# A change to a kernel

A Trainium2 kernel in Tile for eight cores. Each change is traced through the code before it is run; then its result is given, and at the end why.

## The inputs

From the reference program:

~~~python
kernel_name = 'mk_decoder_preln_d1_seqx_r8_8033e1'
~~~

The reference program's inputs, by name, type and shape, before any split over the cores:

~~~text
x: bfloat16 [8, 256, 128]
ctx_1024: bfloat16 [8, 1601, 128]
fside_BxS2_0: bfloat16 [8, 1601]
L0_attn_WQ_w: bfloat16 [128, 128]
L0_attn_WQ_b: bfloat16 [128]
L0_attn_WK_w: bfloat16 [128, 128]
L0_attn_WK_b: bfloat16 [128]
L0_attn_WV_w: bfloat16 [128, 128]
L0_attn_WV_b: bfloat16 [128]
L0_attn_Wo_w: bfloat16 [128, 128]
L0_attn_Wo_b: bfloat16 [128]
L0_xattn_wq: bfloat16 [128, 128]
L0_xattn_bq: bfloat16 [128]
L0_xattn_wk: bfloat16 [128, 128]
L0_xattn_bk: bfloat16 [128]
L0_xattn_wv: bfloat16 [128, 128]
L0_xattn_bv: bfloat16 [128]
L0_xattn_wo: bfloat16 [128, 128]
L0_xattn_bo: bfloat16 [128]
L0_ffn_gate_w: bfloat16 [8, 128]
L0_ffn_w_gate: bfloat16 [8, 128, 256]
L0_ffn_w_up: bfloat16 [8, 128, 256]
L0_ffn_w_down: bfloat16 [8, 256, 128]
~~~

## The kernel

This version passes the check below.

~~~python
import numpy as np
import ml_dtypes
from concourse import mybir, bass
BF = mybir.dt.bfloat16
F16 = mybir.dt.float16
F32 = mybir.dt.float32
ENG = mybir.EngineType
ALU = mybir.AluOpType
ACT = mybir.ActivationFunctionType
SCALE = float(1.0 / np.sqrt(8.0))
SHIFT = 24.0
NEG = -60000.0
B8 = ("core_a", "core_b", "hbm")
def input_shard_spec():
    return {
        "x": (B8, None, None),
        "ctx_1024": (B8, None, None),
        "fside_BxS2_0": (B8, None),
    }
def _tables():
    d = np.arange(128)
    j = d % 8
    perm = np.zeros((128, 128), np.float32)
    for e in range(128):
        if e % 8 < 4:
            perm[e + 4, e] = -1.0
        else:
            perm[e - 4, e] = 1.0
    eye = np.eye(128, dtype=np.float32)
    freq = 1.0 / 10000.0 ** (2.0 * np.arange(4) / 8.0)
    ang = freq[j % 4][:, None] * np.arange(256)[None, :]
    rowm = (d // 32)[:, None] == np.arange(4)[None, :]
    f32 = np.concatenate([np.cos(ang), np.sin(ang), rowm], 1).astype(np.float32)
    mask = np.where(d[:, None] > d[None, :], NEG, 0.0)
    hm = ((d // 8) % 4)[:, None, None] == np.arange(4)[None, :, None]
    hm = np.broadcast_to(hm, (128, 4, 128)).reshape(128, 512)
    hind = (d // 8)[:, None] == np.arange(16)[None, :]
    bm = d[:, None] == np.arange(16)[None, :]
    f16 = np.concatenate([eye, perm, mask, hm, hind, bm], 1).astype(np.float16)
    return f32, f16, eye.astype(ml_dtypes.bfloat16)
def kernel(tc, ins, outs):
    nc = tc.nc
    out = outs[0]
    V, S, T, G = nc.vector, nc.scalar, nc.tensor, nc.gpsimd
    t32, t16, tbf = _tables()
    d32 = nc.inline_tensor(t32, name="kt32")
    d16 = nc.inline_tensor(t16, name="kt16")
    dbf = nc.inline_tensor(tbf, name="ktbf")
    with (
        tc.sbuf_pool(name="const", bufs=1) as cp,
        tc.sbuf_pool(name="work", bufs=2) as wp,
        tc.sbuf_pool(name="pp", bufs=6) as pp,
        tc.psum_pool(name="ps", bufs=1) as ps,
    ):
        def big():
            return ps.tile([128, 1024], F32, name="big", tag="big", bufs=3)
        def small():
            return ps.tile([128, 512], F32, name="misc", tag="misc", bufs=1)
        def new_acc():
            return ps.tile([128, 512], F32, name="acc", tag="acc", bufs=1)
        ctxm = tc.manual_schedule(engines={ENG.PE, ENG.Activation, ENG.DVE, ENG.Pool, ENG.SP})
        ctxm.__enter__()
        def load(name, src, shape, eng=None, dt=BF):
            t = cp.tile(shape, dt, name=name)
            (eng or nc.sync).dma_start(out=t[:], in_=src)
            return t
        def row(n):
            return ins[n][:].rearrange("(o p) -> o p", o=1)
        def tl(name, shape, dt=F32):
            return cp.tile(shape, dt, name=name)
        tiny = tl("tiny", [128, 2])
        V.memset(tiny[:], 0.0)
        zt = tl("zt", [128, 512], F16)
        G.memset(zt[:], 0.0)
        nhalf = tl("nhalf", [128, 1])
        G.memset(nhalf[:], -0.5)
        S.activation(tiny[:, 1:2], tiny[:, 0:1], ACT.Exp)
        x_sb = tl("x_sb", [128, 2, 128], BF)
        xin = ins["x"][0].rearrange("(c p) d -> p c d", p=128)
        nc.sync.dma_start(out=x_sb[:, 0, :], in_=xin[:, 0, :])
        tb = tl("tb", [128, t16.shape[1]], F16)
        nc.sync.dma_start(out=tb[:, 0:256], in_=d16[:, 0:256])
        WK = load("WK", ins["L0_attn_WK_w"][:, :], [128, 128])
        WQ = load("WQ", ins["L0_attn_WQ_w"][:, :], [128, 128])
        nc.sync.dma_start(out=x_sb[:, 1, :], in_=xin[:, 1, :])
        vecA = tl("vecA", [2, 128], BF)
        nc.sync.dma_start(out=vecA[0:1, :], in_=row("L0_attn_WQ_b"))
        nc.sync.dma_start(out=vecA[1:2, :], in_=row("L0_attn_WK_b"))
        cs = load("cs", d32[:, :], [128, 516], dt=F32)
        WV = load("WV", ins["L0_attn_WV_w"][:, :], [128, 128])
        nc.sync.dma_start(out=tb[:, 256:], in_=d16[:, 256:])
        ctx = ins["ctx_1024"][0]
        ctxn = tl("ctxn", [128, 13, 128], BF)
        nc.sync.dma_start(out=ctxn[:, 0:12, :], in_=ctx[0:1536, :].rearrange("(p t) d -> p t d", t=12))
        IB = load("IB", dbf[:, :], [128, 128])
        vecB = tl("vecB", [4, 128], BF)
        for i, n in enumerate(["L0_attn_WV_b", "L0_xattn_bk", "L0_xattn_bq", "L0_xattn_bv"]):
            nc.sync.dma_start(out=vecB[i : i + 1, :], in_=row(n))
        Wo = load("Wo", ins["L0_attn_Wo_w"][:, :], [128, 128])
        ro1 = load("ro1", row("L0_attn_Wo_b"), [1, 128])
        wk = load("wk", ins["L0_xattn_wk"][:, :], [128, 128])
        wv = load("wv", ins["L0_xattn_wv"][:, :], [128, 128])
        wq = load("wq", ins["L0_xattn_wq"][:, :], [128, 128])
        wo = load("wo", ins["L0_xattn_wo"][:, :], [128, 128])
        ro2 = load("ro2", row("L0_xattn_bo"), [1, 128])
        nc.sync.dma_start(out=ctxn[0:65, 12, :], in_=ctx[1536:1601, :])
        gw = load("gw", ins["L0_ffn_gate_w"][:, :], [8, 128])
        wg = load("wg", ins["L0_ffn_w_gate"].rearrange("e d f -> d e f"), [128, 8, 256])
        wu = load("wu", ins["L0_ffn_w_up"].rearrange("e d f -> d e f"), [128, 8, 256])
        wd = load("wd", ins["L0_ffn_w_down"].rearrange("e (p t) d -> p e t d", t=2), [128, 8, 2, 128])
        I16, PERM, MASK = tb[:, 0:128], tb[:, 128:256], tb[:, 256:384]
        HM3 = tb[:, 384:896].rearrange("p (i q) -> p i q", i=4)
        HIND, BM = tb[:, 896:912], tb[:, 912:928]
        COS, SIN, ROWM = cs[:, 0:256], cs[:, 256:512], cs[:, 512:516]
        def warm(n, cols=512):
            p = big()
            for _ in range(n):
                T.matmul(out=p[:, 0:cols], lhsT=zt[:, 0:128], rhs=zt[:, 0:cols], start=True, stop=True, skip_group_check=True)
        warm(9)
        wl = tl("wl", [128, 14], BF)
        fs = ins["fside_BxS2_0"]
        G.dma_start(out=wl[:, 0:12], in_=fs[0, 0:1536].rearrange("(p t) -> p t", t=12))
        G.dma_start(out=wl[0:64, 12:13], in_=fs[0, 1536:1600].rearrange("(p o) -> p o", o=1))
        etile = tl("etile", [128, 8])
        G.memset(etile[:], float(np.e))
        vself = tl("vself", [128, 2, 16, 10], F16)
        V.memset(vself[:, :, :, 8:10], 1.0)
        nshift = tl("nshift", [128, 1])
        V.memset(nshift[:], -SHIFT)
        ones = tl("ones", [128, 128], BF)
        V.memset(ones[:], 1.0)
        KP = tl("KP", [128, 2, 128], BF)
        K13 = tl("K13", [128, 128], BF)
        VP = tl("VP", [128, 8, 2, 9], BF)
        def ln_stats(src, tag):
            mv = wp.tile([128, 2], F32, name="mv" + tag, tag="mv", bufs=3)
            st = wp.tile([128, 6], F32, name="st" + tag, tag="st")
            V.bn_stats(out=st[:], in_=src)
            V.bn_aggr(out=mv[:], in_=st[:])
            r = wp.tile([128, 1], F32, name="r" + tag, tag="r", bufs=3)
            V.tensor_scalar(out=r[:], in0=mv[:, 1:2], scalar1=1e-5, scalar2=None, op0=ALU.add)
            r2 = wp.tile([128, 1], F32, name="r2" + tag, tag="r2", bufs=3)
            G.tensor_tensor(out=r2[:], in0=r[:], in1=nhalf[:], op=ALU.pow)
            return mv, r2
        def ln_apply(src, mv, r2, tag):
            xn = wp.tile([128, 128], F16, name="xn" + tag, tag="xn")
            V.tensor_scalar(out=xn[:], in0=src, scalar1=mv[:, 0:1], scalar2=r2[:], op0=ALU.subtract, op1=ALU.mult)
            return xn
        def transpose_to(dst, src, eng=None):
            p = ps.tile([128, 128], F16, name="tp", tag="misc", bufs=1)
            T.transpose(out=p[:], in_=src, identity=I16)
            if eng is S:
                S.copy(out=dst, in_=p[:])
            else:
                V.tensor_copy(out=dst, in_=p[:])
        WT = tl("WT", [128, 640], BF)
        xnT = tl("xnT", [128, 256], F16)
        bqk = tl("bqk", [128, 2], BF)
        colB = tl("colB", [128, 4])
        ln = [None, None]
        ln[0] = ln_stats(x_sb[:, 0, :], "a0")
        wt = big()
        T.matmul(out=wt[:, 0:256], lhsT=WK[:], rhs=tb[:, 0:256], start=True, stop=True)
        T.matmul(out=wt[:, 256:512], lhsT=WQ[:], rhs=tb[:, 0:256], start=True, stop=True)
        S.copy(out=WT[:, 0:512], in_=wt[:, 0:512])
        ln[1] = ln_stats(x_sb[:, 1, :], "a1")
        m = small()
        T.matmul(out=m[:, 0:2], lhsT=vecA[0:2, :], rhs=I16[0:2, 0:2], start=True, stop=True)
        xn = [None, None]
        xn[0] = ln_apply(x_sb[:, 0, :], *ln[0], "a0")
        V.tensor_copy(out=bqk[:], in_=m[:, 0:2])
        prs = [None, None]
        def qkv_T(c):
            transpose_to(xnT[:, c * 128 : (c + 1) * 128], xn[c][:])
        def qkv_bias(c):
            pr = prs[c] = big()
            for i, (mat, b) in enumerate([(I16, 1), (I16, 0), (PERM, 1), (PERM, 0)]):
                o = (i // 2) * 512 + (i % 2) * 128
                T.matmul(out=pr[:, o : o + 128], lhsT=mat, rhs=bqk[:, b : b + 1].to_broadcast([128, 128]), start=i % 2 == 0, stop=False, skip_group_check=True)
        def qkv_proj(c):
            pr = prs[c]
            cc = slice(c * 128, (c + 1) * 128)
            for i, w in enumerate([0, 2, 1, 3]):
                o = (i // 2) * 512 + (i % 2) * 128
                T.matmul(out=pr[:, o : o + 128], lhsT=WT[:, w * 128 : (w + 1) * 128], rhs=xnT[:, cc], start=False, stop=True, skip_group_check=True)
        rope = tl("rope", [128, 2, 2, 128], F16)
        Qc = [tl(f"qc{c}", [128, 4, 128], F16) for c in range(2)]
        def qkv_rope(c):
            cc = slice(c * 128, (c + 1) * 128)
            pr = prs[c]
            ta = wp.tile([128, 2, 128], F32, name="ta")
            tb2 = wp.tile([128, 2, 128], F32, name="tb2")
            cb = COS[:, cc].unsqueeze(1).to_broadcast([128, 2, 128])
            sb = SIN[:, cc].unsqueeze(1).to_broadcast([128, 2, 128])
            V.tensor_tensor(out=ta[:], in0=pr[:, 0:256].rearrange("p (i q) -> p i q", i=2), in1=cb, op=ALU.mult)
            V.tensor_tensor(out=tb2[:], in0=pr[:, 512:768].rearrange("p (i q) -> p i q", i=2), in1=sb, op=ALU.mult)
            V.tensor_tensor(out=rope[:, c], in0=ta[:], in1=tb2[:], op=ALU.add)
            V.tensor_tensor(out=Qc[c][:], in0=rope[:, c, 1, :].unsqueeze(1).to_broadcast([128, 4, 128]), in1=HM3, op=ALU.mult)
        def qkv_v(c):
            vp = small()
            T.matmul(out=vp[:, 0:128], lhsT=xnT[:, c * 128 : (c + 1) * 128], rhs=WT[:, 512:640], start=True, stop=True)
            S.copy(out=vself[:, c, :, 0:8], in_=vp[:, 0:128].rearrange("p (h j) -> p h j", h=16))
        def s_mask(sc):
            for u in range(2):
                T.matmul(out=sc[:, u * 512 : (u + 1) * 512], lhsT=I16, rhs=MASK.unsqueeze(1).to_broadcast([128, 4, 128]), start=True, stop=False)
        def s_scores(sc, c, kt, half):
            for u in range(2):
                r = slice(64 * half + 32 * u, 64 * half + 32 * u + 32)
                T.matmul(out=sc[:, u * 512 : (u + 1) * 512], lhsT=rope[r, kt, 0, :], rhs=Qc[c][r].rearrange("p i q -> p (i q)"), start=kt != c, stop=True)
        def s_exp(sc):
            P = pp.tile([128, 1024], BF, name="P", tag="P")
            S.activation(P[:], sc[:], ACT.Exp, scale=SCALE, bias=nshift[:])
            return P
        def s_av(acc, P, kt, half, first):
            for hh in range(8):
                h = half * 8 + hh
                T.matmul(out=acc[:, h * 10 : h * 10 + 10], lhsT=P[:, hh * 128 : (hh + 1) * 128], rhs=vself[:, kt, h, :], start=first and hh == 0, stop=True, skip_group_check=True)
        xb = tl("xb", [128, 2, 128])
        bo2 = tl("bo2", [128, 128])
        WoT = tl("WoT", [128, 128], BF)
        x1 = tl("x1", [128, 2, 128])
        x2 = tl("x2", [128, 2, 128])
        xb2 = tl("xb2", [128, 2, 128])
        y = tl("y", [128, 2, 128], BF)
        QX = [tl(f"qx{c}", [128, 4, 128], F16) for c in range(2)]
        QU = [tl(f"qu{c}", [128, 128], F16) for c in range(2)]
        okt = tl("okt", [128, 4, 2, 16])
        def fin(acc, w, base, wT, dst, tag, k):
            st = {}
            def f1():
                r = wp.tile([128, 16], F32, name="rc" + tag, tag="rc")
                a3 = acc[:, 0 : 16 * w].rearrange("p (h j) -> p h j", h=16)
                V.reciprocal(out=r[:], in_=a3[:, :, 8])
                at = st["at"] = wp.tile([128, 16, 8], F16, name="at" + tag, tag="at")
                V.tensor_tensor(out=at[:], in0=a3[:, :, 0:8], in1=r[:].unsqueeze(2).to_broadcast([128, 16, 8]), op=ALU.mult)
                st["r"] = r
            def f2():
                st["aT"] = wp.tile([128, 128], F16, name="aT" + tag, tag="aT")
                transpose_to(st["aT"][:], st["at"][:].rearrange("p h j -> p (h j)"))
            def f3():
                o = small()
                T.matmul(out=o[:, 0:128], lhsT=st["aT"][:], rhs=wT, start=True, stop=True)
                V.tensor_tensor(out=dst, in0=base, in1=o[:, 0:128], op=ALU.add)
            return [f1, f2, f3]
        def to_q(c):
            st = {}
            def q1():
                st["ln"] = ln_stats(x1[:, c, :], f"b{c}")
            def q2():
                st["xn"] = ln_apply(x1[:, c, :], *st["ln"], f"b{c}")
            def xb_():
                G.tensor_tensor(out=xb2[:, c, :], in0=x1[:, c, :], in1=bo2[:], op=ALU.add)
            def q3():
                st["xT"] = wp.tile([128, 128], F16, name="x1T", tag="x1T")
                transpose_to(st["xT"][:], st["xn"][:])
            def q4():
                q = small()
                T.matmul(out=q[:, 0:128], lhsT=wq[:], rhs=st["xT"][:], start=True, stop=True)
                V.tensor_scalar(out=QU[c][:], in0=q[:, 0:128], scalar1=colB[:, 2:3], scalar2=None, op0=ALU.add)
                V.tensor_tensor(out=QX[c][:], in0=QU[c][:].unsqueeze(1).to_broadcast([128, 4, 128]), in1=HM3, op=ALU.mult)
            return [q1, q2, q3, q4, xb_]
        ctxT = tl("ctxT", [128, 14, 128], BF)
        KTr = tl("KTr", [128, 14, 128], BF)
        KTM = tl("KTM", [128, 4, 1536], BF)
        VX = tl("VX", [128, 12, 16, 9], BF)
        V13 = tl("V13", [128, 16, 9], BF)
        wf = tl("wf", [128, 14])
        gwT = tl("gwT", [128, 8], BF)
        def kv(b, ev=None):
            cT = ctxT[:, b * 4 : b * 4 + 4, :].rearrange("p t k -> p (t k)")
            kr = KTr[:, b * 4 : b * 4 + 4, :].rearrange("p t k -> p (t k)")
            def k1():
                p = ps.tile([128, 4, 128], BF, name="ctp", tag="misc", bufs=1)
                for t in range(4):
                    T.transpose(out=p[:, t, :], in_=ctxn[:, b * 4 + t, :], identity=IB[:])
                (S.copy if ev is S else V.tensor_copy)(out=ctxT[:, b * 4 : b * 4 + 4, :], in_=p[:])
            def k2():
                p = small()
                T.matmul(out=p[:], lhsT=wk[:], rhs=cT, start=True, stop=True)
                if ev is S:
                    S.activation(kr, p[:], ACT.Identity, bias=colB[:, 1:2])
                else:
                    V.tensor_scalar(out=kr, in0=p[:], scalar1=colB[:, 1:2], scalar2=None, op0=ALU.add)
            def km(g, eng):
                def f():
                    o = KTM[:, g, b * 512 : (b + 1) * 512]
                    if eng is V:
                        V.tensor_scalar(out=o, in0=kr, scalar1=ROWM[:, g : g + 1], scalar2=None, op0=ALU.mult)
                    else:
                        G.tensor_scalar(out=o, in0=kr, scalar1=ROWM[:, g : g + 1], scalar2=1.0, op0=ALU.mult, op1=ALU.mult)
                return f
            def k3():
                p = small()
                for t in range(4):
                    T.matmul(out=p[:, t * 128 : (t + 1) * 128], lhsT=ctxT[:, b * 4 + t, :], rhs=wv[:], start=True, stop=True, skip_group_check=True)
                V.tensor_tensor(
                    out=VX[:, b * 4 : b * 4 + 4, :, 0:8], in0=p[:].rearrange("p (t h j) -> p t h j", t=4, h=16),
                    in1=wf[:, b * 4 : b * 4 + 4].unsqueeze(2).unsqueeze(3).to_broadcast([128, 4, 16, 8]), op=ALU.mult,
                )
            return k1, k2, km, k3
        def kv_tail():
            st = {}
            def t1():
                p = ps.tile([128, 128], BF, name="ctp2", tag="misc", bufs=1)
                T.transpose(out=p[:, 0:65], in_=ctxn[0:65, 12, :], identity=IB[0:65, 0:65])
                V.tensor_copy(out=ctxT[:, 12, :].rearrange("p (s k) -> p s k", s=2), in_=p[:, 0:64].unsqueeze(1).to_broadcast([128, 2, 64]))
                V.tensor_copy(out=ctxT[:, 13, :], in_=p[:, 64:65].to_broadcast([128, 128]))
            def t2():
                p = small()
                T.matmul(out=p[:, 0:65], lhsT=wk[:], rhs=ctxT[:, 12:14, :].rearrange("p t k -> p (t k)")[:, 64:129], start=True, stop=True)
                V.tensor_scalar(out=KTr[:, 12, 0:65], in0=p[:, 0:65], scalar1=colB[:, 1:2], scalar2=None, op0=ALU.add)
                for pr_ in range(2):
                    for s_ in range(2):
                        g = pr_ + 2 * s_
                        G.tensor_copy(out=KP[32 * g : 32 * g + 32, pr_, 64 * s_ : 64 * s_ + 64], in_=KTr[32 * g : 32 * g + 32, 12, 0:64])
                V.tensor_scalar(out=K13[:, 0:16], in0=HIND, scalar1=KTr[:, 12, 64:65], scalar2=None, op0=ALU.mult)
            def t3():
                p = small()
                for t in (12, 13):
                    T.matmul(out=p[:, (t - 12) * 128 : (t - 11) * 128], lhsT=ctxT[:, t, :], rhs=wv[:], start=True, stop=True, skip_group_check=True)
                T.matmul(out=p[:, 256:264], lhsT=gw[:], rhs=I16[0:8, 0:8], start=True, stop=True, skip_group_check=True)
                p3 = p[:, 0:256].rearrange("p (t h j) -> p t h j", t=2, h=16)
                V.tensor_scalar(out=VP[0:64, :, 0, 0:8], in0=p3[0:64, 0, 0:8, :], scalar1=wf[0:64, 12:13], scalar2=None, op0=ALU.mult)
                V.tensor_scalar(out=VP[64:128, :, 1, 0:8], in0=p3[64:128, 0, 8:16, :], scalar1=wf[64:128, 12:13], scalar2=None, op0=ALU.mult)
                V.scalar_tensor_tensor(out=V13[:, :, 0:8], in0=p3[:, 1, :, :], scalar=wf[:, 13:14], in1=BM.unsqueeze(2).to_broadcast([128, 16, 8]), op0=ALU.mult, op1=ALU.mult)
                V.tensor_copy(out=gwT[:], in_=p[:, 256:264])
            return [t1, t2, t3]
        G.dma_start(out=wl[64:128, 12:13], in_=fs[0, 1536:1600].rearrange("(p o) -> p o", o=1))
        G.dma_start(out=wl[:, 13:14], in_=fs[0:1, 1600:1601].to_broadcast([128, 1]))
        G.memset(KP[:], 0.0)
        G.memset(K13[:], 0.0)
        G.memset(VP[:], 0.0)
        qkv_bias(0)
        qkv_T(0)
        T.matmul(out=wt[:, 512:640], lhsT=WV[:], rhs=I16, start=True, stop=True, skip_group_check=True)
        S.copy(out=WT[:, 512:640], in_=wt[:, 512:640])
        qkv_proj(0)
        xn[1] = ln_apply(x_sb[:, 1, :], *ln[1], "a1")
        qkv_rope(0)
        sc0 = [big(), big()]
        s_mask(sc0[0])
        s_mask(sc0[1])
        qkv_T(1)
        for h in range(2):
            s_scores(sc0[h], 0, 0, h)
        qkv_v(0)
        P0 = [s_exp(sc0[h]) for h in range(2)]
        qkv_bias(1)
        qkv_proj(1)
        qkv_rope(1)
        m = small()
        T.matmul(out=m[:, 0:128], lhsT=Wo[:], rhs=I16, start=True, stop=True)
        V.tensor_copy(out=WoT[:], in_=m[:, 0:128])
        m = small()
        T.matmul(out=m[:, 0:4], lhsT=vecB[0:4, :], rhs=I16[0:4, 0:4], start=True, stop=True)
        V.tensor_copy(out=colB[:], in_=m[:, 0:4])
        V.tensor_scalar(out=wf[:], in0=wl[:], scalar1=1e-20, scalar2=None, op0=ALU.add)
        bvr = tl("bvr", [128, 2, 128], BF)
        G.tensor_tensor(out=bvr[:, 0, :], in0=ones[:], in1=colB[:, 0:1].to_broadcast([128, 128]), op=ALU.mult)
        acc = new_acc()
        s1 = [(0, 0), (0, 1), (1, 0), (1, 1)]
        sc1 = [None] * 4
        P1 = [None] * 4
        def sc_emit(i):
            kt, h = s1[i]
            sc1[i] = big()
            if kt == 1:
                s_mask(sc1[i])
            s_scores(sc1[i], 1, kt, h)
        sc_emit(0)
        s_av(acc, P0[0], 0, 0, True)
        m = small()
        T.matmul(out=m[:, 0:128], lhsT=ones[0:1, :], rhs=ro1[:], start=True, stop=False)
        T.matmul(out=m[:, 0:128], lhsT=bvr[:, 0, :], rhs=WoT[:], start=False, stop=True)
        V.tensor_tensor(out=xb[:], in0=x_sb[:], in1=m[:, 0:128].unsqueeze(1).to_broadcast([128, 2, 128]), op=ALU.add)
        sc_emit(1)
        s_av(acc, P0[1], 0, 1, False)
        P1[0] = s_exp(sc1[0])
        f0 = fin(acc, 10, xb[:, 0, :], WoT[:], x1[:, 0, :], "s0", 0)
        f0[0]()
        sc_emit(2)
        f0[1]()
        P1[1] = s_exp(sc1[1])
        f0[2]()
        qkv_v(1)
        kb0 = kv(0, S)
        G.tensor_tensor(out=bvr[:, 1, :], in0=ones[:], in1=colB[:, 3:4].to_broadcast([128, 128]), op=ALU.mult)
        q0 = to_q(0)
        q0[0]()
        m = small()
        T.matmul(out=m[:, 0:128], lhsT=ones[0:1, :], rhs=ro2[:], start=True, stop=False)
        T.matmul(out=m[:, 0:128], lhsT=bvr[:, 1, :], rhs=wo[:], start=False, stop=True)
        S.copy(out=bo2[:], in_=m[:, 0:128])
        kb0[0]()
        P1[2] = s_exp(sc1[2])
        sc_emit(3)
        q0[1]()
        q0[2]()
        kb0[1]()
        P1[3] = s_exp(sc1[3])
        q0[3]()
        kb0[2](0, V)()
        kb0[2](1, V)()
        kb0[2](2, G)()
        kb0[2](3, G)()
        kb0[3]()
        G.tensor_copy(out=VX[:, :, :, 8], in_=wf[:, 0:12].unsqueeze(2).to_broadcast([128, 12, 16]))
        G.tensor_copy(out=VP[0:64, :, 0, 8], in_=wf[0:64, 12:13].to_broadcast([64, 8]))
        G.tensor_copy(out=VP[64:128, :, 1, 8], in_=wf[64:128, 12:13].to_broadcast([64, 8]))
        q0[4]()
        V.tensor_scalar(out=V13[:, :, 8], in0=BM, scalar1=wf[:, 13:14], scalar2=None, op0=ALU.mult)
        acc = new_acc()
        for i, (kt, h) in enumerate(s1):
            s_av(acc, P1[i], kt, h, i == 0)
        f1 = fin(acc, 10, xb[:, 1, :], WoT[:], x1[:, 1, :], "s1", 1)
        f1[0]()
        accs = [None, None]
        a_first = [True, True]
        def grp_scores(c, lhs):
            q = QX[c][:].rearrange("p i q -> p (i q)")
            sc = big()
            for u in range(2):
                T.matmul(out=sc[:, u * 512 : (u + 1) * 512], lhsT=lhs[u], rhs=q, start=True, stop=True)
            return sc
        def item(c, kind, t=0, half=0):
            if kind == "g":
                lhs = [KTM[:, 2 * half + u, t * 128 : (t + 1) * 128] for u in range(2)]
            else:
                lhs = [KP[:, 0, :], KP[:, 1, :]]
            return (c, kind, t, half, lhs)
        def av(it, P):
            c, kind, t, half, _ = it
            if accs[c] is None:
                accs[c] = new_acc()
            acc = accs[c]
            if kind == "g":
                for hh in range(8):
                    h = half * 8 + hh
                    T.matmul(out=acc[:, h * 9 : h * 9 + 9], lhsT=P[:, hh * 128 : (hh + 1) * 128], rhs=VX[:, t, h, :], start=a_first[c], stop=True, skip_group_check=True)
                    a_first[c] = False
            else:
                a4 = acc[:, 0:144].rearrange("p (s h j) -> p h s j", s=2, h=8)
                for h in range(8):
                    T.matmul(out=a4[:, h, :, :], lhsT=P[:, h * 128 : (h + 1) * 128], rhs=VP[:, h, :, :], start=False, stop=True, skip_group_check=True)
        def odd(c):
            def f():
                sc = small()
                T.matmul(out=sc[:, 0:128], lhsT=K13[:], rhs=QU[c][:], start=True, stop=True)
                P = wp.tile([128, 128], BF, name="P13", tag="P13")
                S.activation(P[:], sc[:, 0:128], ACT.Exp, scale=SCALE)
                odd.P = P
            def g():
                T.matmul(out=accs[c][:, 0:144], lhsT=odd.P[:], rhs=V13[:].rearrange("p h j -> p (h j)"), start=False, stop=True, skip_group_check=True)
            return [f, g]
        def ffn_pieces(c, last):
            st = {}
            def prep1():
                st["ln"] = ln_stats(x2[:, c, :], f"c{c}")
            def prep2():
                st["xn"] = ln_apply(x2[:, c, :], *st["ln"], f"c{c}")
            def prep3():
                xT = st["xT"] = wp.tile([128, 128], F16, name="x3T", tag="x3T")
                transpose_to(xT[:], st["xn"][:])
                st["hT"] = wp.tile([128, 16, 128], BF, name="hT", tag="hT")
                st["th"] = {}
                st["gu"] = {}
            def route1():
                p = small()
                T.matmul(out=p[:, 0:8], lhsT=st["xT"][:], rhs=gwT[:], start=True, stop=True)
                lg = st["lg"] = wp.tile([128, 8], F32, name="lg", tag="lg")
                V.tensor_copy(out=lg[:], in_=p[:, 0:8])
                m8 = st["m8"] = wp.tile([128, 8], F32, name="m8", tag="m8")
                V.max(out=m8[:], in_=lg[:])
                z = wp.tile([128, 8], F32, name="z", tag="z")
                V.tensor_scalar(out=z[:], in0=lg[:], scalar1=m8[:, 0:1], scalar2=None, op0=ALU.subtract)
                ex = st["ex"] = wp.tile([128, 8], F32, name="ex", tag="ex")
                G.tensor_tensor(out=ex[:], in0=etile[:], in1=z[:], op=ALU.pow)
            def route2():
                Z = wp.tile([128, 1], F32, name="Z", tag="Z")
                V.reduce_sum(out=Z[:], in_=st["ex"][:], axis=mybir.AxisListType.X)
                cw = st["cw"] = wp.tile([128, 8], F32, name="cw", tag="cw")
                sm = wp.tile([128, 1], F32, name="sm", tag="sm")
                V.scalar_tensor_tensor(out=cw[:], in0=st["lg"][:], scalar=st["m8"][:, 1:2], in1=st["ex"][:], op0=ALU.is_ge, op1=ALU.mult, accum_out=sm[:])
                V.scalar_tensor_tensor(out=sm[:], in0=Z[:], scalar=1e-20, in1=sm[:], op0=ALU.mult, op1=ALU.add)
                rs = wp.tile([128, 1], F32, name="rs", tag="rs")
                V.reciprocal(out=rs[:], in_=sm[:])
                V.tensor_scalar(out=cw[:], in0=cw[:], scalar1=rs[:], scalar2=1.0 if last else 0.5, op0=ALU.mult, op1=ALU.mult)
            def mm(qd):
                def f():
                    gu = st["gu"][qd] = big()
                    for k in range(4):
                        e, fh = (qd * 4 + k) // 2, k % 2
                        T.matmul(out=gu[:, k * 128 : (k + 1) * 128], lhsT=wg[:, e, fh::2], rhs=st["xT"][:], start=True, stop=True, skip_group_check=True)
                    for k in range(4):
                        e, fh = (qd * 4 + k) // 2, k % 2
                        T.matmul(out=gu[:, 512 + k * 128 : 512 + (k + 1) * 128], lhsT=wu[:, e, fh::2], rhs=st["xT"][:], start=True, stop=True, skip_group_check=True)
                return f
            def act(qd):
                def f():
                    th = st["th"][qd] = wp.tile([128, 512], F32, name="th", tag="th", bufs=4)
                    if last:
                        S.activation(th[:], st["gu"][qd][:, 0:512], ACT.Silu)
                    else:
                        S.activation(th[:], st["gu"][qd][:, 0:512], ACT.Tanh, scale=0.5)
                return f
            def mul(qd):
                def f():
                    th, gu = st["th"][qd], st["gu"][qd]
                    if not last:
                        V.scalar_tensor_tensor(out=th[:], in0=th[:], scalar=1.0, in1=gu[:, 0:512], op0=ALU.add, op1=ALU.mult)
                    V.tensor_tensor(out=st["hT"][:, qd * 4 : qd * 4 + 4, :].rearrange("p k q -> p (k q)"), in0=th[:], in1=gu[:, 512:1024], op=ALU.mult)
                return f
            def down(qd):
                def f():
                    yo = ps.tile([128, 512], F32, name="yo", tag=("misc", "acc")[qd % 2 if last else 0], bufs=1)
                    for e2 in range(2):
                        e = qd * 2 + e2
                        for fh in range(2):
                            T.matmul(out=yo[:, e2 * 128 : (e2 + 1) * 128], lhsT=st["hT"][:, e * 2 + fh, :], rhs=wd[:, e, fh, :], start=fh == 0, stop=fh == 1, skip_group_check=True)
                    st["yo", qd] = yo
                return f
            def comb(qd):
                def f():
                    yo = st["yo", qd]
                    for e2 in range(2):
                        e = qd * 2 + e2
                        cur = st.get(("c", e2), x2[:, c, :] if e2 == 0 else None)
                        dst = wp.tile([128, 128], F32, name="ya", tag=f"ya{e2}")[:]
                        if cur is None:
                            V.tensor_scalar(out=dst, in0=yo[:, e2 * 128 : (e2 + 1) * 128], scalar1=st["cw"][:, e : e + 1], scalar2=None, op0=ALU.mult)
                        else:
                            V.scalar_tensor_tensor(out=dst, in0=yo[:, e2 * 128 : (e2 + 1) * 128], scalar=st["cw"][:, e : e + 1], in1=cur, op0=ALU.mult, op1=ALU.add)
                        st["c", e2] = dst
                    if qd == 3:
                        V.tensor_tensor(out=y[:, c, :], in0=st["c", 0], in1=st["c", 1], op=ALU.add)
                return f
            return prep1, prep2, prep3, route1, route2, mm, act, mul, down, comb
        def seq(*fs_):
            def f():
                for g in fs_:
                    g()
            return f
        items = []
        hooks = {}
        for c in range(2):
            base = len(items)
            its = [item(c, "g", t, h) for t in range(12) for h in range(2)]
            its.insert(20, item(c, "p"))
            items += its
            o = odd(c)
            hooks.setdefault(base + 21, []).append(o[0])
            hooks.setdefault(base + 22, []).append(o[1])
        def hook(i, *f):
            hooks.setdefault(i, []).extend(f)
        q1 = to_q(1)
        kb1, kb2 = kv(1), kv(2)
        hook(0, f1[1])
        hook(1, f1[2], q1[0])
        hook(2, kb1[0], q1[1])
        hook(3, kb1[1])
        hook(4, kb1[2](0, V), kb1[2](1, V), kb1[2](2, G), kb1[2](3, G), kb1[3])
        hook(6, q1[2])
        hook(7, q1[3], q1[4])
        hook(9, kb2[0])
        hook(10, kb2[1])
        hook(11, kb2[2](0, V), kb2[2](1, V), kb2[2](2, G), kb2[2](3, G), kb2[3])
        for i, f in enumerate(kv_tail()):
            hook(13 + i, f)
        n = len(items)
        B = n // 2
        prep1, prep2, prep3, route1, route2, mm, act, mul, down, comb = ffn_pieces(0, False)
        def x0fin():
            x0 = fin(accs[0], 9, xb2[:, 0, :], wo[:], x2[:, 0, :], "x0", 2)
            hook(B, x0[1])
            hook(B + 1, x0[2], prep1)
            hook(B + 2, prep2)
            x0[0]()
        hook(B - 1, x0fin)
        hook(B + 3, prep3)
        hook(B + 4, route1)
        hook(B + 5, route2)
        for qd in range(4):
            b = B + 6 + 4 * qd
            hook(b, mm(qd), act(qd))
            hook(b + 1, mul(qd))
            hook(b + 2, down(qd), comb(qd))
        scs = {}
        scs[0] = grp_scores(0, items[0][4])
        scs[1] = grp_scores(0, items[1][4])
        for i in range(n):
            it = items[i]
            P = pp.tile([128, 1024], BF, name="P", tag="P")
            S.activation(P[:], scs.pop(i)[:], ACT.Exp, scale=SCALE)
            if i + 2 < n:
                scs[i + 2] = grp_scores(items[i + 2][0], items[i + 2][4])
            av(it, P)
            for f in hooks.get(i, []):
                f()
        xf = fin(accs[1], 9, xb2[:, 1, :], wo[:], x2[:, 1, :], "x1", 3)
        S.activation(tiny[:, 1:2], tiny[:, 0:1], ACT.Silu)
        for f in xf:
            f()
        prep1, prep2, prep3, route1, route2, mm, act, mul, down, comb = ffn_pieces(1, True)
        prep1()
        prep2()
        prep3()
        mm(0)()
        act(0)()
        route1()
        mm(1)()
        act(1)()
        mul(0)()
        mm(2)()
        act(2)()
        mul(1)()
        down(0)()
        mm(3)()
        act(3)()
        down(1)()
        mul(2)()
        route2()
        comb(0)()
        down(2)()
        mul(3)()
        comb(1)()
        down(3)()
        comb(2)()
        comb(3)()
        ctxm.__exit__(None, None, None)
        every = tl("every", [128, 8, 2, 128], BF)
        with tc.collective(replica_groups=[list(range(8))], shared_outs=[every[:]], sems=1) as cc:
            (recv,) = cc.sems
            cc.remote_dma_broadcast_einops(every[:], y[:], remote_sem=recv, repeat="R p c f -> S p R c f")
            cc.wait_inc(recv, 16, acquire=[every[:]])
        nc.sync.dma_start(out=out[:, :, :].rearrange("r (c p) f -> p r c f", p=128), in_=every[:])
~~~

## The check

Each version is built for the chip and then run in the instruction-level simulator with its race detector on. The run must end, and the outputs must be finite and agree with the reference within bounds. A version can fail by a data race, a semaphore race, a deadlock, NaN or inf, wrong values, a read of memory that it has not written, or a refusal by the build. The simulator fills memory that was never written with NaN and refuses most reads of bytes that still belong to an earlier tile. Tile gives a tile its slot at its first write; tiles of one tag take their slots in the order in which the code first writes them, while other ready work may be reordered; a deadlock over slots is found when the kernel is built.

## Change 1, to the kernel above

~~~diff
--- before.py
+++ after.py
@@ -80,27 +80,27 @@
         nc.sync.dma_start(out=x_sb[:, 0, :], in_=xin[:, 0, :])
         tb = tl("tb", [128, t16.shape[1]], F16)
         nc.sync.dma_start(out=tb[:, 0:256], in_=d16[:, 0:256])
+        vecA = tl("vecA", [2, 128], BF)
+        G.dma_start(out=vecA[0:1, :], in_=row("L0_attn_WQ_b"))
+        G.dma_start(out=vecA[1:2, :], in_=row("L0_attn_WK_b"))
         WK = load("WK", ins["L0_attn_WK_w"][:, :], [128, 128])
         WQ = load("WQ", ins["L0_attn_WQ_w"][:, :], [128, 128])
+        cs = load("cs", d32[:, :], [128, 516], dt=F32)
         nc.sync.dma_start(out=x_sb[:, 1, :], in_=xin[:, 1, :])
-        vecA = tl("vecA", [2, 128], BF)
-        nc.sync.dma_start(out=vecA[0:1, :], in_=row("L0_attn_WQ_b"))
-        nc.sync.dma_start(out=vecA[1:2, :], in_=row("L0_attn_WK_b"))
-        cs = load("cs", d32[:, :], [128, 516], dt=F32)
+        nc.sync.dma_start(out=tb[:, 256:], in_=d16[:, 256:])
         WV = load("WV", ins["L0_attn_WV_w"][:, :], [128, 128])
-        nc.sync.dma_start(out=tb[:, 256:], in_=d16[:, 256:])
         ctx = ins["ctx_1024"][0]
         ctxn = tl("ctxn", [128, 13, 128], BF)
         nc.sync.dma_start(out=ctxn[:, 0:12, :], in_=ctx[0:1536, :].rearrange("(p t) d -> p t d", t=12))
         IB = load("IB", dbf[:, :], [128, 128])
+        wk = load("wk", ins["L0_xattn_wk"][:, :], [128, 128])
         vecB = tl("vecB", [4, 128], BF)
         for i, n in enumerate(["L0_attn_WV_b", "L0_xattn_bk", "L0_xattn_bq", "L0_xattn_bv"]):
             nc.sync.dma_start(out=vecB[i : i + 1, :], in_=row(n))
         Wo = load("Wo", ins["L0_attn_Wo_w"][:, :], [128, 128])
         ro1 = load("ro1", row("L0_attn_Wo_b"), [1, 128])
-        wk = load("wk", ins["L0_xattn_wk"][:, :], [128, 128])
+        wq = load("wq", ins["L0_xattn_wq"][:, :], [128, 128])
         wv = load("wv", ins["L0_xattn_wv"][:, :], [128, 128])
-        wq = load("wq", ins["L0_xattn_wq"][:, :], [128, 128])
         wo = load("wo", ins["L0_xattn_wo"][:, :], [128, 128])
         ro2 = load("ro2", row("L0_xattn_bo"), [1, 128])
         nc.sync.dma_start(out=ctxn[0:65, 12, :], in_=ctx[1536:1601, :])
@@ -116,7 +116,7 @@
             p = big()
             for _ in range(n):
                 T.matmul(out=p[:, 0:cols], lhsT=zt[:, 0:128], rhs=zt[:, 0:cols], start=True, stop=True, skip_group_check=True)
-        warm(9)
+        warm(5)
         wl = tl("wl", [128, 14], BF)
         fs = ins["fside_BxS2_0"]
         G.dma_start(out=wl[:, 0:12], in_=fs[0, 0:1536].rearrange("(p t) -> p t", t=12))
@@ -137,10 +137,9 @@
             st = wp.tile([128, 6], F32, name="st" + tag, tag="st")
             V.bn_stats(out=st[:], in_=src)
             V.bn_aggr(out=mv[:], in_=st[:])
-            r = wp.tile([128, 1], F32, name="r" + tag, tag="r", bufs=3)
-            V.tensor_scalar(out=r[:], in0=mv[:, 1:2], scalar1=1e-5, scalar2=None, op0=ALU.add)
             r2 = wp.tile([128, 1], F32, name="r2" + tag, tag="r2", bufs=3)
-            G.tensor_tensor(out=r2[:], in0=r[:], in1=nhalf[:], op=ALU.pow)
+            V.tensor_scalar(out=mv[:, 1:2], in0=mv[:, 1:2], scalar1=1e-5, scalar2=None, op0=ALU.add)
+            G.tensor_tensor(out=r2[:], in0=mv[:, 1:2], in1=nhalf[:], op=ALU.pow)
             return mv, r2
         def ln_apply(src, mv, r2, tag):
             xn = wp.tile([128, 128], F16, name="xn" + tag, tag="xn")
@@ -163,7 +162,6 @@
         T.matmul(out=wt[:, 0:256], lhsT=WK[:], rhs=tb[:, 0:256], start=True, stop=True)
         T.matmul(out=wt[:, 256:512], lhsT=WQ[:], rhs=tb[:, 0:256], start=True, stop=True)
         S.copy(out=WT[:, 0:512], in_=wt[:, 0:512])
-        ln[1] = ln_stats(x_sb[:, 1, :], "a1")
         m = small()
         T.matmul(out=m[:, 0:2], lhsT=vecA[0:2, :], rhs=I16[0:2, 0:2], start=True, stop=True)
         xn = [None, None]
@@ -330,31 +328,30 @@
         G.memset(KP[:], 0.0)
         G.memset(K13[:], 0.0)
         G.memset(VP[:], 0.0)
+        qkv_T(0)
         qkv_bias(0)
-        qkv_T(0)
-        T.matmul(out=wt[:, 512:640], lhsT=WV[:], rhs=I16, start=True, stop=True, skip_group_check=True)
-        S.copy(out=WT[:, 512:640], in_=wt[:, 512:640])
         qkv_proj(0)
-        xn[1] = ln_apply(x_sb[:, 1, :], *ln[1], "a1")
+        ln[1] = ln_stats(x_sb[:, 1, :], "a1")
         qkv_rope(0)
         sc0 = [big(), big()]
         s_mask(sc0[0])
         s_mask(sc0[1])
-        qkv_T(1)
+        T.matmul(out=wt[:, 512:640], lhsT=WV[:], rhs=I16, start=True, stop=True, skip_group_check=True)
+        S.copy(out=WT[:, 512:640], in_=wt[:, 512:640])
         for h in range(2):
             s_scores(sc0[h], 0, 0, h)
-        qkv_v(0)
         P0 = [s_exp(sc0[h]) for h in range(2)]
+        xn[1] = ln_apply(x_sb[:, 1, :], *ln[1], "a1")
+        qkv_T(1)
+        vp = small()
+        T.matmul(out=vp[:, 0:128], lhsT=xnT[:, 0:128], rhs=WT[:, 512:640], start=True, stop=True)
+        V.tensor_copy(out=vself[:, 0, :, 0:8], in_=vp[:, 0:128].rearrange("p (h j) -> p h j", h=16))
         qkv_bias(1)
         qkv_proj(1)
         qkv_rope(1)
         m = small()
-        T.matmul(out=m[:, 0:128], lhsT=Wo[:], rhs=I16, start=True, stop=True)
-        V.tensor_copy(out=WoT[:], in_=m[:, 0:128])
-        m = small()
         T.matmul(out=m[:, 0:4], lhsT=vecB[0:4, :], rhs=I16[0:4, 0:4], start=True, stop=True)
         V.tensor_copy(out=colB[:], in_=m[:, 0:4])
-        V.tensor_scalar(out=wf[:], in0=wl[:], scalar1=1e-20, scalar2=None, op0=ALU.add)
         bvr = tl("bvr", [128, 2, 128], BF)
         G.tensor_tensor(out=bvr[:, 0, :], in0=ones[:], in1=colB[:, 0:1].to_broadcast([128, 128]), op=ALU.mult)
         acc = new_acc()
@@ -367,52 +364,60 @@
             if kt == 1:
                 s_mask(sc1[i])
             s_scores(sc1[i], 1, kt, h)
+        kb0 = kv(0)
+        m = small()
+        T.matmul(out=m[:, 0:128], lhsT=Wo[:], rhs=I16, start=True, stop=True)
+        V.tensor_copy(out=WoT[:], in_=m[:, 0:128])
         sc_emit(0)
         s_av(acc, P0[0], 0, 0, True)
+        kb0[0]()
+        sc_emit(1)
+        s_av(acc, P0[1], 0, 1, False)
+        f0 = fin(acc, 10, xb[:, 0, :], WoT[:], x1[:, 0, :], "s0", 0)
+        f0[0]()
+        P1[0] = s_exp(sc1[0])
+        P1[1] = s_exp(sc1[1])
         m = small()
         T.matmul(out=m[:, 0:128], lhsT=ones[0:1, :], rhs=ro1[:], start=True, stop=False)
         T.matmul(out=m[:, 0:128], lhsT=bvr[:, 0, :], rhs=WoT[:], start=False, stop=True)
         V.tensor_tensor(out=xb[:], in0=x_sb[:], in1=m[:, 0:128].unsqueeze(1).to_broadcast([128, 2, 128]), op=ALU.add)
-        sc_emit(1)
-        s_av(acc, P0[1], 0, 1, False)
-        P1[0] = s_exp(sc1[0])
-        f0 = fin(acc, 10, xb[:, 0, :], WoT[:], x1[:, 0, :], "s0", 0)
-        f0[0]()
+        f0[1]()
         sc_emit(2)
-        f0[1]()
-        P1[1] = s_exp(sc1[1])
         f0[2]()
-        qkv_v(1)
-        kb0 = kv(0, S)
-        G.tensor_tensor(out=bvr[:, 1, :], in0=ones[:], in1=colB[:, 3:4].to_broadcast([128, 128]), op=ALU.mult)
         q0 = to_q(0)
         q0[0]()
-        m = small()
-        T.matmul(out=m[:, 0:128], lhsT=ones[0:1, :], rhs=ro2[:], start=True, stop=False)
-        T.matmul(out=m[:, 0:128], lhsT=bvr[:, 1, :], rhs=wo[:], start=False, stop=True)
-        S.copy(out=bo2[:], in_=m[:, 0:128])
-        kb0[0]()
         P1[2] = s_exp(sc1[2])
         sc_emit(3)
+        kb0[1]()
         q0[1]()
+        P1[3] = s_exp(sc1[3])
         q0[2]()
-        kb0[1]()
-        P1[3] = s_exp(sc1[3])
-        q0[3]()
         kb0[2](0, V)()
-        kb0[2](1, V)()
         kb0[2](2, G)()
         kb0[2](3, G)()
+        kb0[2](1, V)()
+        q0[3]()
+        V.tensor_scalar(out=wf[:], in0=wl[:], scalar1=1e-20, scalar2=None, op0=ALU.add)
         kb0[3]()
-        G.tensor_copy(out=VX[:, :, :, 8], in_=wf[:, 0:12].unsqueeze(2).to_broadcast([128, 12, 16]))
-        G.tensor_copy(out=VP[0:64, :, 0, 8], in_=wf[0:64, 12:13].to_broadcast([64, 8]))
-        G.tensor_copy(out=VP[64:128, :, 1, 8], in_=wf[64:128, 12:13].to_broadcast([64, 8]))
-        q0[4]()
-        V.tensor_scalar(out=V13[:, :, 8], in0=BM, scalar1=wf[:, 13:14], scalar2=None, op0=ALU.mult)
         acc = new_acc()
         for i, (kt, h) in enumerate(s1):
+            if i == 2:
+                qkv_v(1)
             s_av(acc, P1[i], kt, h, i == 0)
         f1 = fin(acc, 10, xb[:, 1, :], WoT[:], x1[:, 1, :], "s1", 1)
+        def prep_late():
+            G.tensor_copy(out=VX[:, :, :, 8], in_=wf[:, 0:12].unsqueeze(2).to_broadcast([128, 12, 16]))
+            G.tensor_tensor(out=bvr[:, 1, :], in0=ones[:], in1=colB[:, 3:4].to_broadcast([128, 128]), op=ALU.mult)
+        def bo2_():
+            m = small()
+            T.matmul(out=m[:, 0:128], lhsT=ones[0:1, :], rhs=ro2[:], start=True, stop=False)
+            T.matmul(out=m[:, 0:128], lhsT=bvr[:, 1, :], rhs=wo[:], start=False, stop=True)
+            V.tensor_copy(out=bo2[:], in_=m[:, 0:128])
+            q0[4]()
+            G.tensor_copy(out=VP[0:64, :, 0, 8], in_=wf[0:64, 12:13].to_broadcast([64, 8]))
+            G.tensor_copy(out=VP[64:128, :, 1, 8], in_=wf[64:128, 12:13].to_broadcast([64, 8]))
+            V.tensor_scalar(out=V13[:, :, 8], in0=BM, scalar1=wf[:, 13:14], scalar2=None, op0=ALU.mult)
+        prep_late()
         f1[0]()
         accs = [None, None]
         a_first = [True, True]
@@ -474,7 +479,10 @@
                 z = wp.tile([128, 8], F32, name="z", tag="z")
                 V.tensor_scalar(out=z[:], in0=lg[:], scalar1=m8[:, 0:1], scalar2=None, op0=ALU.subtract)
                 ex = st["ex"] = wp.tile([128, 8], F32, name="ex", tag="ex")
-                G.tensor_tensor(out=ex[:], in0=etile[:], in1=z[:], op=ALU.pow)
+                if last:
+                    G.tensor_tensor(out=ex[:], in0=etile[:], in1=z[:], op=ALU.pow)
+                else:
+                    S.activation(ex[:], z[:], ACT.Exp)
             def route2():
                 Z = wp.tile([128, 1], F32, name="Z", tag="Z")
                 V.reduce_sum(out=Z[:], in_=st["ex"][:], axis=mybir.AxisListType.X)
@@ -485,30 +493,47 @@
                 rs = wp.tile([128, 1], F32, name="rs", tag="rs")
                 V.reciprocal(out=rs[:], in_=sm[:])
                 V.tensor_scalar(out=cw[:], in0=cw[:], scalar1=rs[:], scalar2=1.0 if last else 0.5, op0=ALU.mult, op1=ALU.mult)
-            def mm(qd):
-                def f():
-                    gu = st["gu"][qd] = big()
+            def mm2(p):
+                def f():
+                    gu = st["gu"][p] = small()
+                    for part, w in enumerate((wg, wu)):
+                        for fh in range(2):
+                            o = part * 256 + fh * 128
+                            T.matmul(out=gu[:, o : o + 128], lhsT=w[:, p, fh::2], rhs=st["xT"][:], start=True, stop=True, skip_group_check=True)
+                return f
+            def act2(p):
+                def f():
+                    th = st["th"][p] = wp.tile([128, 256], F32, name="th2", tag="th2", bufs=2)
+                    S.activation(th[:], st["gu"][p][:, 0:256], ACT.Tanh, scale=0.5)
+                return f
+            def mul2(p):
+                def f():
+                    th, gu = st["th"][p], st["gu"][p]
+                    V.scalar_tensor_tensor(out=th[:], in0=th[:], scalar=1.0, in1=gu[:, 0:256], op0=ALU.add, op1=ALU.mult)
+                    V.tensor_tensor(out=st["hT"][:, p * 2 : p * 2 + 2, :].rearrange("p k q -> p (k q)"), in0=th[:], in1=gu[:, 256:512], op=ALU.mult)
+                return f
+            def gmm(qd, part):
+                def f():
+                    t_ = st.get(("b", qd // 2, part))
+                    if t_ is None:
+                        t_ = st["b", qd // 2, part] = big()
+                    w = (wg, wu)[part]
                     for k in range(4):
                         e, fh = (qd * 4 + k) // 2, k % 2
-                        T.matmul(out=gu[:, k * 128 : (k + 1) * 128], lhsT=wg[:, e, fh::2], rhs=st["xT"][:], start=True, stop=True, skip_group_check=True)
-                    for k in range(4):
-                        e, fh = (qd * 4 + k) // 2, k % 2
-                        T.matmul(out=gu[:, 512 + k * 128 : 512 + (k + 1) * 128], lhsT=wu[:, e, fh::2], rhs=st["xT"][:], start=True, stop=True, skip_group_check=True)
+                        o = (qd % 2) * 512 + k * 128
+                        T.matmul(out=t_[:, o : o + 128], lhsT=w[:, e, fh::2], rhs=st["xT"][:], start=True, stop=True, skip_group_check=True)
                 return f
             def act(qd):
                 def f():
                     th = st["th"][qd] = wp.tile([128, 512], F32, name="th", tag="th", bufs=4)
-                    if last:
-                        S.activation(th[:], st["gu"][qd][:, 0:512], ACT.Silu)
-                    else:
-                        S.activation(th[:], st["gu"][qd][:, 0:512], ACT.Tanh, scale=0.5)
+                    S.activation(th[:], st["b", qd // 2, 0][:, (qd % 2) * 512 : (qd % 2) * 512 + 512], ACT.Silu)
                 return f
             def mul(qd):
                 def f():
-                    th, gu = st["th"][qd], st["gu"][qd]
-                    if not last:
-                        V.scalar_tensor_tensor(out=th[:], in0=th[:], scalar=1.0, in1=gu[:, 0:512], op0=ALU.add, op1=ALU.mult)
-                    V.tensor_tensor(out=st["hT"][:, qd * 4 : qd * 4 + 4, :].rearrange("p k q -> p (k q)"), in0=th[:], in1=gu[:, 512:1024], op=ALU.mult)
+                    V.tensor_tensor(
+                        out=st["hT"][:, qd * 4 : qd * 4 + 4, :].rearrange("p k q -> p (k q)"), in0=st["th"][qd][:],
+                        in1=st["b", qd // 2, 1][:, (qd % 2) * 512 : (qd % 2) * 512 + 512], op=ALU.mult,
+                    )
                 return f
             def down(qd):
                 def f():
@@ -534,7 +559,7 @@
                     if qd == 3:
                         V.tensor_tensor(out=y[:, c, :], in0=st["c", 0], in1=st["c", 1], op=ALU.add)
                 return f
-            return prep1, prep2, prep3, route1, route2, mm, act, mul, down, comb
+            return dict(prep1=prep1, prep2=prep2, prep3=prep3, route1=route1, route2=route2, mm2=mm2, act2=act2, mul2=mul2, gmm=gmm, act=act, mul=mul, down=down, comb=comb)
         def seq(*fs_):
             def f():
                 for g in fs_:
@@ -557,33 +582,43 @@
         hook(0, f1[1])
         hook(1, f1[2], q1[0])
         hook(2, kb1[0], q1[1])
-        hook(3, kb1[1])
-        hook(4, kb1[2](0, V), kb1[2](1, V), kb1[2](2, G), kb1[2](3, G), kb1[3])
-        hook(6, q1[2])
-        hook(7, q1[3], q1[4])
+        hook(3, kb1[1], kb1[2](0, V), kb1[2](1, V), kb1[2](2, G), kb1[2](3, G))
+        hook(4, kb1[3])
+        hook(5, q1[2])
+        hook(6, q1[3])
+        hook(7, bo2_, q1[4])
         hook(9, kb2[0])
-        hook(10, kb2[1])
-        hook(11, kb2[2](0, V), kb2[2](1, V), kb2[2](2, G), kb2[2](3, G), kb2[3])
+        hook(10, kb2[1], kb2[2](0, V), kb2[2](1, V), kb2[2](2, G), kb2[2](3, G))
+        hook(11, kb2[3])
         for i, f in enumerate(kv_tail()):
             hook(13 + i, f)
         n = len(items)
         B = n // 2
-        prep1, prep2, prep3, route1, route2, mm, act, mul, down, comb = ffn_pieces(0, False)
+        F0 = ffn_pieces(0, False)
         def x0fin():
             x0 = fin(accs[0], 9, xb2[:, 0, :], wo[:], x2[:, 0, :], "x0", 2)
             hook(B, x0[1])
-            hook(B + 1, x0[2], prep1)
-            hook(B + 2, prep2)
+            hook(B + 1, x0[2], F0["prep1"])
+            hook(B + 2, F0["prep2"])
             x0[0]()
         hook(B - 1, x0fin)
-        hook(B + 3, prep3)
-        hook(B + 4, route1)
-        hook(B + 5, route2)
+        hook(B + 3, F0["prep3"])
+        hook(B + 4, F0["route1"])
+        late = []
+        b = B + 5
         for qd in range(4):
-            b = B + 6 + 4 * qd
-            hook(b, mm(qd), act(qd))
-            hook(b + 1, mul(qd))
-            hook(b + 2, down(qd), comb(qd))
+            for pp_ in range(2):
+                p = 2 * qd + pp_
+                hook(b, F0["mm2"](p))
+                hook(b + 1, F0["act2"](p), F0["mul2"](p))
+                b += 2
+            if qd == 0:
+                hook(b, F0["route2"])
+            if b < n - 1:
+                hook(b, F0["down"](qd), F0["comb"](qd))
+                b += 1
+            else:
+                late.append(qd)
         scs = {}
         scs[0] = grp_scores(0, items[0][4])
         scs[1] = grp_scores(0, items[1][4])
@@ -598,30 +633,43 @@
                 f()
         xf = fin(accs[1], 9, xb2[:, 1, :], wo[:], x2[:, 1, :], "x1", 3)
         S.activation(tiny[:, 1:2], tiny[:, 0:1], ACT.Silu)
-        for f in xf:
-            f()
-        prep1, prep2, prep3, route1, route2, mm, act, mul, down, comb = ffn_pieces(1, True)
-        prep1()
-        prep2()
-        prep3()
-        mm(0)()
+        F1 = ffn_pieces(1, True)
+        xf[0]()
+        for qd in late:
+            F0["down"](qd)()
+        xf[1]()
+        warm(6, 128)
+        xf[2]()
+        warm(24, 128)
+        F1["prep1"]()
+        for qd in late:
+            F0["comb"](qd)()
+        F1["prep2"]()
+        F1["prep3"]()
+        warm(6, 128)
+        gmm, act, mul, down, comb = (F1[k] for k in ("gmm", "act", "mul", "down", "comb"))
+        gmm(0, 0)()
+        F1["route1"]()
         act(0)()
-        route1()
-        mm(1)()
+        gmm(1, 0)()
         act(1)()
+        gmm(0, 1)()
         mul(0)()
-        mm(2)()
+        gmm(1, 1)()
+        mul(1)()
+        gmm(2, 0)()
         act(2)()
-        mul(1)()
+        gmm(3, 0)()
+        act(3)()
         down(0)()
-        mm(3)()
-        act(3)()
+        gmm(2, 1)()
+        mul(2)()
+        gmm(3, 1)()
         down(1)()
-        mul(2)()
-        route2()
+        F1["route2"]()
+        mul(3)()
         comb(0)()
         down(2)()
-        mul(3)()
         comb(1)()
         down(3)()
         comb(2)()
~~~

### Trace

**Step 1. The hunks.**
- Loads: `vecA` moves to the G queue; `cs`, the `tb` tail, `wk` and `wq` move earlier. Same shapes, same bytes.
- `warm(9)` becomes `warm(5)`; one `big` tile.
- `ln_stats`: tag `r` goes; epsilon is added in place in `mv[:, 1:2]`.
- `ln[1]` moves after `qkv_proj(0)`. The WV matmul into `wt[:, 512:640]` moves after both `s_mask` calls. `qkv_v(0)` becomes an inline `vp` copied by V.
- The middle section is reordered: `WoT`, `wf`, `kb0`, `xb`, `qkv_v(1)`, `bo2_`, `prep_late`. Tags `misc`, `acc`, `big`.
- `route1` for `c=0` uses an ACT Exp.
- `mm` is replaced by `mm2`/`act2`/`mul2` on tag `misc`, with `th2` (bufs=2), and by `gmm`/`act`/`mul` on `big`.
- The hook schedule and the `late` list are new; the tail gains three `warm` calls.

**Step 2. Loads.** Is `vecA` written before `T.matmul(out=m[:, 0:2], lhsT=vecA[0:2, :] ...)`? Both `G.dma_start` lines precede it in code, under the same tile, so the dependency is tracked. Each is BF to BF, without a cast. `cs` and `tb` keep their names and ranges. These moves change time only.

**Step 3. `ln_stats`.** `V.tensor_scalar(out=mv[:, 1:2], in0=mv[:, 1:2], ...)` overwrites the variance with identical in and out elements. Does anything read the old variance? `ln_apply` reads only `mv[:, 0:1]` and `r2`. The pow on G reads SBUF. Values are unchanged.

**Step 4. `wt` held across `sc0`.** `big` has 3 slots. First writes run in this order: warm (A), wt (B), pr0 (C), sc0[0], sc0[1]. Can sc0[1] get a slot while `wt` still awaits `T.matmul(out=wt[:, 512:640], ...)`, which PE reaches only after `s_mask(sc0[1])`? Warm's tile has no reader, so A goes to sc0[0]. pr0's last readers are the two V multiplies in `qkv_rope(0)`, which come earlier in code and need no PE results later than those of `qkv_proj(0)`. If slots come from a pool of free ones, C goes to sc0[1]. A strict rotation would demand B and stop here. Allocation from the free pool is Tile's stated method, so C serves. pr1 then takes B after `S.copy(out=WT[:, 512:640], ...)`.

**Step 5. `misc` in the middle section (bufs=1).** Each tile here must be drained before the next first write. `m` for `bqk` is copied by V before `qkv_T(0)`. `tp` is copied, then `vp` is copied to `vself[:, 0]`. `colB`, `WoT`, the kb0[0] transposes, the `xb` sum, f0[1], f0[2], kb0[1], q0[2], q0[3], kb0[3] and `qkv_v(1)` each write and then drain within the same helper. f0[2] reads `xb`, written just before f0[1]. `wf` is written before `kb0[3]`. `vself[:, 1]` is filled at `i == 2`, the first `kt == 1`. No pair overlaps.

**Step 6. Late preparation.** Column 8 of `VX` is written by `prep_late()` before the item loop. Column 8 of `VP` and `V13` is written in `bo2_` at hook 7; the first reader is item 20 or hook 22. `bo2` is written inside `bo2_` before `q0[4]()` and the hook's `q1[4]`; `xb2[:, 0]` is read at hook 26. KTM block 1 is written at hook 3; t=4 is item 8, whose scores issue at i=6. Block 2 is written at hook 10; t=8 is item 16, issued at i=14. All reads follow their writes.

**Step 7. Hook indices, by hand.** Each `its` has 24 + 1 = 25 items, so bases are 0 and 25, n = 50 and B = 25. Start b = 30.
- qd 0: mm2(0)@30, act2/mul2(0)@31, mm2(1)@32, act2/mul2(1)@33, route2/down/comb@34.
- qd 1: 35, 36, 37, 38, down@39.
- qd 2: 40, 41, 42, 43, down@44.
- qd 3: mm2(6)@45, act2/mul2(6)@46, mm2(7)@47, act2/mul2(7)@48; b = 49, `49 < 49` is false, so late = [3].

`mm2` opens a `misc` tile that lives across a hook boundary: `gu = st["gu"][p] = small()`, read one hook later by `act2` and `mul2`. Does another `misc` tile begin in between?

For p=0, between hooks 30 and 31, only `grp_scores` (big) and `av` (acc) run. The middle trip p=3, 37 to 38, is the same.

For p=6, `odd(1)` is hooked by `hooks.setdefault(base + 21, []).append(o[0])`, that is at 25 + 21 = 46, appended when `items` is built and thus ahead of the later `hook(46, act2(6), mul2(6))`. List 46 is [odd f, act2(6), mul2(6)].

**Step 8. Following hook 46.**
- Hook 45: PE writes gu[6] into the only `misc` slot.
- Iteration 46, odd f: `sc = small()` and `T.matmul(out=sc[:, 0:128], lhsT=K13[:], ...)`. This first write needs the slot, held until gu[6]'s last reader, mul2(6): `V.tensor_tensor(... in1=gu[:, 256:512] ...)`.
- mul2(6) needs `th`, written by act2(6): `S.activation(th[:], st["gu"][p][:, 0:256], ACT.Tanh, scale=0.5)`.
- On ACT, odd f's `S.activation(P[:], sc[:, 0:128], ACT.Exp, ...)` precedes act2(6), and it waits on the PE write to `sc`.

The chain closes: odd matmul → mul2(6) → act2(6) → odd Exp → odd matmul. Could ACT take act2(6) first? `tc.manual_schedule(engines={ENG.PE, ENG.Activation, ...})` covers PE, ACT and DVE up to `ctxm.__exit__`, which puts these streams in code order. The `misc` pool has `bufs=1`, so no spare slot breaks the cycle.

In the version before, `mm` used `big`, and only `down` used `misc`, drained by `comb` in the same hook. Hook 46 had no `misc` tile open.

**Step 9. Remaining places.** The `c=0` odd f at hook 21 meets no open gu. In the tail, late down(3) writes `yo` on `misc` before xf[1], whose transpose also needs `misc`; the matching `comb` comes after xf[2] and prep1:

`F0["down"](qd)()` … `xf[1]()` … `F0["comb"](qd)()`.

What tag does this `yo` have? `("misc", "acc")[qd % 2 if last else 0]` with last False gives `misc`. So the transpose in xf[1] waits for comb(3) on V, while V must first run xf[1]'s `tensor_copy` from that transpose: a second cycle, PE ↔ V. The four `gmm` tiles on three `big` slots are harmless: `b(1,1)` waits for the gate tile read by act(0) and act(1), both earlier.

**Step 10. Weighing.** Two cycles over the single `misc` slot appear, at hook 46 and in the tail, both independent of timing. The hook-46 cycle is met first. Step 4's slot choice would only add another stall of the same kind. No race or wrong value precedes them. The forecast is a slot deadlock, found while the kernel is built.

Verdict before the run: it deadlocks (chance of passing: 3 in 100).

### Result

The version deadlocked.

~~~text
concourse.bass_interp.DeadlockException: Deadlock detected!
Tile misc_1283 (needed by I-1284, InstMatmult from kernel.py::453) is waiting for a slot of tag 'misc' (without tag= or offset=, a tile's tag is its name) of pool 'ps' (bufs=1); all of that tag's slots are held by misc_1265.
If the tiles on a line above must be live at the same time, raise bufs= for their tag or give some of them another tag.
Core 0, ins I-1286, InstActivation from kernel.py::455 deadlocked waiting for instruction I-1284, InstMatmult from kernel.py::453 to complete in instruction I-1286
Core 0, ins I-1288, InstActivation from kernel.py::507 deadlocked waiting for instruction I-1286, InstActivation from kernel.py::455 to start in instruction I-1288
Core 0, ins I-1289, InstTensorScalarPtr from kernel.py::512 deadlocked waiting for instruction I-1288, InstActivation from kernel.py::507 to complete in instruction I-1289
Core 0, ins I-1290, InstTensorTensor from kernel.py::513 deadlocked waiting for instruction I-1289, InstTensorScalarPtr from kernel.py::512 to complete in instruction I-1290
Core 0, ins I-1292, InstActivation from kernel.py::628 deadlocked waiting for instruction I-1288, InstActivation from kernel.py::507 to start in instruction I-1292
Core 0, ins I-1294, InstMatmult from kernel.py::428 deadlocked waiting for instruction I-1284, InstMatmult from kernel.py::453 to start in instruction I-1294
Core 0, ins I-1295, InstMatmult from kernel.py::428 deadlocked waiting for instruction I-1294, InstMatmult from kernel.py::428 to start in instruction I-1295
Core 0, ins I-1296, InstMatmult from kernel.py::444 deadlocked waiting for instruction I-1292, InstActivation from kernel.py::628 to complete in instruction I-1296
Core 0, ins I-1296, InstMatmult from kernel.py::444 deadlocked waiting for instruction I-1295, InstMatmult from kernel.py::428 to start in instruction I-1296
Core 0, ins I-1297, InstMatmult from kernel.py::444 deadlocked waiting for
~~~

## Trying a fix

Step 8 found it: misc_1265 is likely gu[6], misc_1283 the `sc` of `odd(1)`, needed by I-1284; I-1286 is its Exp, I-1288 act2(6), I-1290 mul2(6). `odd` must start after mul2(6). Step 9's tail cycle needs late down(3) off `misc`; `acc` is free after xf[0]. The message is cut.

~~~diff
--- before.py
+++ after.py
@@ -538,5 +538,5 @@
             def down(qd):
                 def f():
-                    yo = ps.tile([128, 512], F32, name="yo", tag=("misc", "acc")[qd % 2 if last else 0], bufs=1)
+                    yo = ps.tile([128, 512], F32, name="yo", tag=("misc", "acc")[qd % 2 if last or qd == 3 else 0], bufs=1)
                     for e2 in range(2):
                         e = qd * 2 + e2
@@ -574,6 +574,6 @@
             items += its
             o = odd(c)
-            hooks.setdefault(base + 21, []).append(o[0])
-            hooks.setdefault(base + 22, []).append(o[1])
+            hooks.setdefault(base + 22, []).append(o[0])
+            hooks.setdefault(base + 23, []).append(o[1])
         def hook(i, *f):
             hooks.setdefault(i, []).extend(f)
~~~

At hook 47 `odd` follows mul2(6) and its Exp drains `sc` before mm2(7). For c=0 the pair moves to 22 and 23, still before `x0fin` at 24. The late `yo` takes `acc` after xf[0] has read accs[1], and comb(3) frees it before the last chunk's down(1). PSUM space is unchanged. The main risk is a wrong value or race in the changed code, none of which has run yet. Chance of passing: 88 in 100.

The patched version passed the check.

The pass confirms that the patched version has neither circle and gives right values in the check; it was not run on a chip. The patch cures the fault for the check. It gives up little: `odd` comes one item later, also for `c=0`, which had no fault, and the late `down(3)` waits for the reads of `accs[1]` in `xf[0]`. No run tested the `yo` hunk alone. The line "`odd` must start after mul2(6)" is too strict: `odd` could also have opened and drained its tile before `mm2(6)`. The tail likewise did not need another tag, since `comb(3)` could have been placed before `xf[1]`.

## Why change 1 failed

The rule is that of a one-slot tag under a manual schedule: a later first write waits for the last use of the tile that holds the slot, so that use must not be queued behind anything that needs the new tile. Before the change, the loop's `misc` tiles were drained within the hook that opened them. The same rule condemns the tail, where `comb(3)` stood behind the copy in `xf[1]` on the DVE queue.

On a chip. The build stops while the instructions are being ordered, so no program exists and nothing reaches a chip.

The trace in hindsight. The forecast was right, by the right cause: steps 7 and 8 decided it. Step 7 is false in "Hook indices, by hand" where it says "For p=0, between hooks 30 and 31, only `grp_scores` (big) and `av` (acc) run": the loop also issues the item's Exp, on ACT, which opens no `misc` tile. Step 8 is too narrow where it says that in the version before "only `down` used `misc`": `odd`, `prep3` and `route1`, among others, used it too, each drained within its own hook, so its conclusion stands. Step 8 also calls `misc` a pool; it is a one-slot tag of the pool `ps`. Step 4 weighed a free pool against strict rotation and took the free pool as Tile's stated method; the patched version passed with those lines unchanged, so that doubt is settled for the free slot. The message shows nothing of step 9's second circle; the patched version puts that `yo` on `acc`.

To carry over. When a change lets a tile of a one-slot tag stay open across other code, whether hooks or plain calls, search everything between its first write and last reader, with hook appends made earlier in the code, for another first write of that tag. If there is one, ask whether the last reader, or anything it waits for, is queued behind that write or a user of the new tile.
